# A change to a kernel

A Trainium2 kernel in raw Bass. Each change is traced through the code before it is run; then its result is given, and at the end why.

## The inputs

The reference program's inputs, by name, type and shape:

~~~text
L0_attn_x: float32 [16, 512, 256]
L0_attn_norm_w: float32 [256]
L0_attn_norm_b: float32 [256]
L0_attn_in_proj_w: float32 [1288, 256]
L0_attn_conv_w: float32 [768, 4]
L0_attn_conv_b: float32 [768]
L0_attn_dt_bias: float32 [8]
L0_attn_A_log: float32 [8]
L0_attn_D: float32 [8]
L0_attn_rms_w: float32 [512]
L0_attn_out_proj_w: float32 [256, 512]
L0_ffn_tile_sigs: float32 [8, 256]
L0_ffn_W: float32 [8, 256, 256]
L0_ffn_b: float32 [8, 256]
~~~

## The kernel

This version passes the check below. Parts that the changes do not touch are left out, as marked.

~~~python
import concourse.bass as bass
from concourse import mybir
from contextlib import ExitStack
import numpy as np
P = 128
SEQS, SEQ, DM = 16, 512, 256
TOK = SEQS * SEQ
NCH = TOK // P
CPS = SEQ // P
KT = DM // P
H, HD, NST = 8, 64, 128
DI = H * HD
ZT = DI // P
XT = (DI + 2 * NST) // P
DPROJ = 2 * DI + 2 * NST + H
TAPS = 4
E = 8
FT = NCH + E
FG = 8
WEIGHTS_REST, ROWS_REST = 2384 + 1536, 1024
EPS = 1e-5
WS = 64.0
PARTS = 3
def program(nc, x, norm_w, norm_b, in_proj_w, conv_w, conv_b, dt_bias, A_log, D, rms_w, out_proj_w,
            tile_sigs, ffn_W, ffn_b, out):
    fp32, fp16, bf16, i32 = mybir.dt.float32, mybir.dt.float16, mybir.dt.bfloat16, mybir.dt.int32
    ACT, ALU, AX = mybir.ActivationFunctionType, mybir.AluOpType, mybir.AxisListType
    xT_d = nc.dram_tensor("xT_scratch", (SEQS, P, 2 * KT * SEQ), fp16).ap()
    cs_d = nc.dram_tensor("cs_scratch", (PARTS * H, TOK), bf16).ap()
    sorted_d = nc.dram_tensor("sorted_scratch", (FT * P, DM), fp32).ap()
    gate_d = nc.dram_tensor("gate_scratch", (FT * P, DM), fp32).ap()
    x_g = x.rearrange("b (c p) d -> b p c d", p=P)
    out_g = out.rearrange("b (c p) d -> b p c d", p=P)
    ctx = ExitStack()
    with ctx:
        def sem(name):
            return ctx.enter_context(nc.semaphore(name))
        def sbuf(stack, name, shape, dt=fp32):
            return stack.enter_context(nc.sbuf_tensor(name, shape, dt))
        bankL = ctx.enter_context(nc.psum_tensor("bankL", [P, 2 * 512], fp32))
        bank = [ctx.enter_context(nc.psum_tensor(f"bank{i}", [P, 512], fp32)) for i in range(6)]
        ident = sbuf(ctx, "ident", [P, P])
        ident_b = sbuf(ctx, "ident_b", [P, P], bf16)
        wz = sbuf(ctx, "w_in", [P, 2, KT, DPROJ], fp16)
        wo = sbuf(ctx, "w_out", [P, 2, ZT, DM], fp16)
        zbias = sbuf(ctx, "zbias", [P, DI], fp16)
        pick = sbuf(ctx, "pick", [P, P], fp16)
        xbias = sbuf(ctx, "xbias", [P, XT])
        cw = sbuf(ctx, "cw", [P, XT, TAPS])
        cb = sbuf(ctx, "cb", [P, XT])
        D_bc = sbuf(ctx, "D_bc", [P, H])
        blk = sbuf(ctx, "blk", [PARTS * H, H, P], bf16)
        maskneg = sbuf(ctx, "maskneg", [P, P], bf16)
        norm_st = sbuf(ctx, "norm_st", [P, NCH, 2])
        dt_all = sbuf(ctx, "dt_all", [P, NCH, H])
        w_all = sbuf(ctx, "w_all", [P, NCH, H])
        ea_all = sbuf(ctx, "ea_all", [P, NCH, H])
        tot_all = sbuf(ctx, "tot_all", [P, NCH, H])
        pos_all = sbuf(ctx, "pos_all", [P, NCH], i32)
        epsc = sbuf(ctx, "epsc", [P, 1])
        mhalf = sbuf(ctx, "mhalf", [P, 8])
        low_stack, high_stack = ExitStack(), ExitStack()
        sd_all = sbuf(low_stack, "sd_all", [P, NCH, 2 * H])
        mhi = sbuf(low_stack, "mhi", [P, KT, 2 * H], fp16)
        mlo = sbuf(low_stack, "mlo", [P, KT, 2 * H], fp16)
        dtb = sbuf(low_stack, "dtb", [P, H])
        a_bc = sbuf(low_stack, "a_bc", [P, H])
        nwb = sbuf(low_stack, "nwb", [P, 2, KT])
        rev = sbuf(low_stack, "rev", [P, E])
        octal = sbuf(low_stack, "octal", [P, FG])
        tri = sbuf(low_stack, "tri", [P, P])
        suf = sbuf(low_stack, "suf", [P, P])
        ones = sbuf(low_stack, "ones", [P, P])
        ones_b = sbuf(low_stack, "ones_b", [P, P], bf16)
        stri_b = sbuf(low_stack, "stri_b", [P, P], bf16)
        zrow = sbuf(low_stack, "zrow", [P, DM * 4])
        xg = sbuf(low_stack, "xg", [P, 4, CPS, DM])
        w_stack = ExitStack()
        wrow = sbuf(w_stack, "wrow", [P, 11, DM])
        wT = sbuf(w_stack, "wT", [P, KT, DPROJ])
        worow = sbuf(w_stack, "worow", [P, KT, DI])
        wo32 = sbuf(w_stack, "wo32", [P, ZT, DM])
        rmsw = sbuf(w_stack, "rmsw", [P, ZT])
        sig = sbuf(w_stack, "sig", [P, DM])
        neg = sbuf(w_stack, "neg", [P, KT, E])
        nbrep = sbuf(w_stack, "nbrep", [P, KT, P])
        nw64 = sbuf(w_stack, "nw64", [P, KT])
        w_stack.close()
        p1_stack = ExitStack()
        x1g = sbuf(p1_stack, "x1g", [P, 2, CPS, DM])
        xTs = sbuf(p1_stack, "xTs", [P, 2, 2, KT, SEQ], fp16)
        bst = sbuf(p1_stack, "bst", [P, 2, CPS, 6])
        mv = sbuf(p1_stack, "mv", [P, 2, CPS, 2])
        var2 = sbuf(p1_stack, "var2", [P, 2, CPS, 2])
        rs2 = sbuf(p1_stack, "rs2", [P, 2, CPS, 2])
        p1_stack.close()
        t = [sbuf(low_stack, f"t{i}", [P, NCH * H]) for i in range(5)]
        csp = sbuf(low_stack, "csp", [P, NCH, PARTS * H], bf16)
        csT = sbuf(low_stack, "csT", [PARTS * H, TOK], bf16)
        rt = [sbuf(low_stack, f"rt{i}", [P, NCH * H]) for i in range(3)]
        ohb = sbuf(low_stack, "ohb", [P, NCH * E], bf16)
        keep = sbuf(low_stack, "keep", [P, E, NCH])
        sm = sbuf(low_stack, "sm", [P, 6, NCH])
        smi = sbuf(low_stack, "smi", [P, E], i32)
        tile_no = sbuf(low_stack, "tile_no", [P, FT])
        tmp_te = sbuf(low_stack, "tmp_te", [P, FT])
        wide_te = sbuf(low_stack, "wide_te", [P, FT // 2 * E])
        fstage = sbuf(low_stack, "fstage", [P, E, DM])
        fw = sbuf(high_stack, "ffn_w", [P, 2, KT, E, DM], fp16)
        fb = sbuf(high_stack, "ffn_b", [P, E, DM], fp16)
        te = sbuf(high_stack, "tile_expert", [P, FT // FG], i32)
        rows_stack = ExitStack()
        xn_all = sbuf(rows_stack, "xn_all", [P, NCH, DM])
        sx = sbuf(rows_stack, "sx", [P, 4, CPS, DM])
        idx = sbuf(rows_stack, "idx", [P, 4, CPS], i32)
        rows_stack.close()
        ft = sbuf(high_stack, "ffn_x", [P, FG, DM])
        fxT = sbuf(high_stack, "ffn_xT", [P, 4, 2, KT, P], fp16)
        gt = sbuf(high_stack, "ffn_gate", [P, 4, DM])
        high_stack.close()
        low_stack.close()
        xT = sbuf(ctx, "xT", [P, 2, 2, KT, SEQ], fp16)
        vraw = sbuf(ctx, "vraw", [P, XT, TAPS - 1 + SEQ])
        xc = sbuf(ctx, "xc", [P, 2, XT, SEQ])
        sz = sbuf(ctx, "sz", [P, 2, CPS, DI])
        y = sbuf(ctx, "y", [P, 2, DI])
        yo = sbuf(ctx, "yo", [P, DI])
        S = sbuf(ctx, "S", [P, DI])
        Sd = sbuf(ctx, "Sd", [P, DI])
        yT = sbuf(ctx, "yT", [P, 2, DI], fp16)
        yn = sbuf(ctx, "yn", [P, DI])
        ysq = sbuf(ctx, "ysq", [P, DI])
        xn = sbuf(ctx, "xn", [P, CPS, DM])
        ssq = sbuf(ctx, "ssq", [P, CPS])
        ms = sbuf(ctx, "ms", [P, CPS])
        rstd = sbuf(ctx, "rstd", [P, CPS])
        gidx = sbuf(ctx, "gidx", [P, 2, CPS], i32)
        sbuf(ctx, "expert_weights_rest", [P, WEIGHTS_REST])
        fo = sbuf(ctx, "fo", [P, 2, DM])
        gin = sbuf(ctx, "gin", [P, 2, CPS, DM])
        ob = sbuf(ctx, "ob", [P, CPS, DM])
        sbuf(ctx, "expert_rows_rest", [P, ROWS_REST])
        xin = sbuf(ctx, "xin", [P, 2, CPS, DM])
        csl = sbuf(ctx, "csl", [32, 2, SEQ], bf16)
        csr = sbuf(ctx, "csr", [32, 2, H, CPS, P], bf16)
        Em = sbuf(ctx, "Em", [P, 2, H, P])
        xsT = sbuf(ctx, "xsT", [P, 2, DI])
        Xdt = sbuf(ctx, "Xdt", [P, 2, DI])
        Xw = sbuf(ctx, "Xw", [P, 2, DI])
        xD = sbuf(ctx, "xD", [P, 2, DI])
        BT = sbuf(ctx, "BT", [P, NST])
        w_loaded, small_loaded, fw_loaded = sem("w_loaded"), sem("small_loaded"), [sem("fw_loaded0"), sem("fw_loaded1")]
        fb_loaded, fw_split, fstep, fw_ready, st_ready = (sem(n) for n in ("fb_loaded", "fw_split", "ffn_weight_step", "fw_ready", "st_ready"))
        xs_ready = sem("xs_ready")
        yT_lo, yn_ready = sem("yT_lo"), sem("yn_ready")
        te_ready, vraw_ready = sem("te_ready"), sem("vraw_ready")
        const_ready, pstep = sem("const_ready"), sem("pool_setup_step")
        wtr_done, wtr_evac = sem("wtr_done"), sem("wtr_evac")
        wlink, bias_mm, nb_ready = sem("setup_vector_step"), sem("bias_mm"), sem("nb_ready")
        setup_done, zero_written, z_ready = sem("setup_done"), sem("zero_written"), sem("zeros_ready")
        x_loaded = [sem(f"x_loaded{r}") for r in range(4)]
        aggr_go, scatter_go, gather_go = sem("aggr_go"), sem("scatter_go"), sem("gather_go")
        stats, aggr, var_ready, rs_ready, x1_ready, xn_ready = (
            sem(n) for n in ("stats_done", "aggr_done", "var_ready", "rs_ready", "x1_ready", "xn_ready"))
        T_done, hi_ready, lo_ready, sc_done, sd_ready = (sem(n) for n in ("T_done", "hi_ready", "lo_ready", "sc_done", "sd_ready"))
        xT_stored = [sem(f"xT_stored{r}") for r in range(2)]
        vstep, softexp_in, softexp_out, a_ready, cs_mm, cs_copied, exps_done = (sem(n) for n in (
            "vstep", "softexp_in", "softexp_out", "a_ready", "cs_mm", "cs_copied", "exps_done"))
        csp_ready, csT_done, csT_evac, cs_stored = (sem(n) for n in ("csp_ready", "csT_done", "csT_evac", "cs_stored"))
        oh_ready, rank_mm, pos_ready = (sem(n) for n in ("oh_ready", "rank_mm", "pos_ready"))
        sx_loaded = [sem(f"sx_loaded{r}") for r in range(4)]
        scattered = [sem(f"scattered{r}") for r in range(4)]
        ft_loaded = [sem(f"ft_loaded{r}") for r in range(FG)]
        fT_done, fhi, flo, fmm, fsilu = (sem(n) for n in ("fT_done", "ffn_hi", "ffn_lo", "ffn_mm", "ffn_silu"))
        g_stored = [sem(f"g_stored{r}") for r in range(4)]
        main_const = sem("main_const")
        xT_loaded = [sem(f"xT_loaded{b}") for b in range(2)]
        cs_loaded = [sem(f"cs_loaded{b}") for b in range(2)]
        xin_loaded = [sem(f"xin_loaded{b}") for b in range(2)]
        g_loaded = [sem(f"g_loaded{b}") for b in range(2)]
        inproj_done, inproj_evac, tap0, conv_step, xc_ready, sz_ready = (sem(n) for n in (
            "inproj_done", "inproj_evac", "tap0_ready", "conv_step", "xc_ready", "sz_ready"))
        xsT_done, xsT_evac, L_done, exp_done, B_done, B_evac, G_done = (sem(n) for n in (
            "xsT_done", "xsT_evac", "L_done", "exp_done", "B_done", "B_evac", "G_done"))
        yoff_done, yd_done, snew_done, yT_done, yT_hi, o_done = (sem(n) for n in (
            "yoff_done", "yd_done", "snew_done", "yT_done", "yT_hi", "o_done"))
        X_ready, M_ready, yo_ready, y_raw, S_ready, fin_step = (sem(n) for n in (
            "X_ready", "M_ready", "yo_ready", "y_raw", "S_ready", "fin_step"))
        Xw_ready, xD_ready, Sd_ready, yD_ready, gated, sq_done, ms_ready, rstd_ready, gidx_ready, xn_done = (sem(n) for n in (
            "Xw_ready", "xD_ready", "Sd_ready", "yD_ready", "gated", "sq_done", "ms_ready", "rstd_ready", "gidx_ready", "xn_done"))
        out_stored = sem("out_stored")
        NW = 11
        wcols = [(i * P, min(P, DPROJ - i * P)) for i in range(NW)]
        N_SMALL = 16 * 11
        f_in = lambda r: (bank[0], bank[1], bank[4], bank[5])[r % 4][:, 0:DM]
        f_out = lambda r: (bank[2][:, 0:DM], bank[3][:, 0:DM], bankL[:, 0:DM], bankL[:, 512:512 + DM])[r % 4]
        block = ctx.enter_context(nc.Block())
        @block.sync
        def _(sp):
            sp.dma_start(wrow[:, 0:10, :], in_proj_w[0:10 * P, :].rearrange("(m p) d -> p m d", p=P)).then_inc(w_loaded, 16)
            sp.dma_start(wrow[0:H, 10, :], in_proj_w[10 * P:DPROJ, :]).then_inc(w_loaded, 16)
            sp.dma_start(worow[:, :, :], out_proj_w.rearrange("(m p) c -> p m c", p=P)).then_inc(w_loaded, 16)
            sp.dma_start(sig[0:E, :], tile_sigs).then_inc(w_loaded, 16)
            with nc.allow_non_contiguous_dma(reason="small vectors by channel"):
                sp.dma_start(nwb[:, 0, :], norm_w.rearrange("(k p) -> p k", p=P)).then_inc(small_loaded, 16)
                sp.dma_start(nwb[:, 1, :], norm_b.rearrange("(k p) -> p k", p=P)).then_inc(small_loaded, 16)
                sp.dma_start(rmsw[:, :], rms_w.rearrange("(k p) -> p k", p=P)).then_inc(small_loaded, 16)
                sp.dma_start(cw[:, :, :], conv_w.rearrange("(m p) t -> p m t", p=P)).then_inc(small_loaded, 16)
                sp.dma_start(cb[:, :], conv_b.rearrange("(m p) -> p m", p=P)).then_inc(small_loaded, 16)
                sp.dma_start(dtb[:, :], dt_bias.partition_broadcast(P)).then_inc(small_loaded, 16)
                sp.dma_start(a_bc[:, :], A_log.partition_broadcast(P)).then_inc(small_loaded, 16)
                sp.dma_start(D_bc[:, :], D.partition_broadcast(P)).then_inc(small_loaded, 16)
            for r in range(4):
                sp.dma_start(xg[:, r, :, :], x_g[r]).then_inc(x_loaded[r], 16)
            sp.dma_start(fstage[:, :, :], ffn_W[:, 0:P, :].rearrange("e p d -> p e d")).then_inc(fw_loaded[0], 16)
            def zeros(n):
                sp.dma_start(sorted_d.rearrange("(n p c) d -> n p (c d)", p=P, c=4)[n], zrow[:, :]).then_inc(zero_written, 16)
            sp.wait_ge(z_ready, 1)
            def first_pass(q, more):
                for r in range(4):
                    j = 4 * q + r
                    sp.wait_ge(xn_ready, j + 1)
                    if more:
                        sp.dma_start(xg[:, r, :, :], x_g[j + 4]).then_inc(x_loaded[r], 16)
                    sp.wait_ge(lo_ready, j + 1)
                    sp.dma_start(xT_d[j], xTs[:, r % 2, :, :, :].rearrange("p a k t -> p (a k t)")).then_inc(xT_stored[r % 2], 16)
                    zeros(j)
            with sp.Fori(0, 3) as q:
                first_pass(q, True)
            first_pass(3, False)
            for n in range(SEQS, FT // 4):
                zeros(n)
            def rows(g, r, q):
                if q is not None:
                    sp.wait_ge(scattered[r], 16 * CPS * q)
                sp.dma_start(sx[:, r, :, :].rearrange("p c d -> p (c d)"),
                             xn_all[:, bass.ts(g, CPS), :].rearrange("p c d -> p (c d)")).then_inc(sx_loaded[r], 16)
                sp.dma_start(idx[:, r, :], pos_all[:, bass.ts(g, CPS)]).then_inc(sx_loaded[r], 16)
            sp.wait_ge(pos_ready, 1)
            for g in range(4):
                rows(g, g, None)
            with sp.Fori(1, SEQS // 4) as q:
                for r in range(4):
                    rows(4 * q + r, r, q)
            def load_rest(s, b):
                sp.dma_start(xin[:, b, :, :], x_g[s]).then_inc(xin_loaded[b], 16)
                src = cs_d.rearrange("r (s t) -> s r t", t=SEQ)[s]
                sp.dma_start(csl[0:PARTS * H, b, :], src).then_inc(cs_loaded[b], 16)
                sp.dma_start(csr[PARTS * H:PARTS * (H + 1), b, :, :, :].rearrange("o h c l -> o h (c l)"),
                             src.rearrange("(o h) t -> o h t", h=H)).then_inc(cs_loaded[b], 16)
            for r in range(4):
                sp.wait_ge(scattered[r], 16 * SEQS)
            for r in range(FG):
                sp.dma_start(ft[:, r, :], sorted_d[r * P:(r + 1) * P, :]).then_inc(ft_loaded[r], 16)
            def expert_io(q, more):
                for r in range(FG):
                    n = FG * q + r
                    if more:
                        sp.wait_ge(fT_done, n + 1)
                        sp.dma_start(ft[:, r, :], sorted_d.rearrange("(n p) d -> n p d", p=P)[n + FG]).then_inc(ft_loaded[r], 16)
                    sp.wait_ge(fsilu, n + 1)
                    sp.dma_start(gate_d.rearrange("(n p) d -> n p d", p=P)[n], gt[:, r % 4, :]).then_inc(g_stored[r % 4], 16)
# ... lines 263 to 269 left out
            def load_seq(s, b):
                sp.dma_start(xT[:, b, :, :, :].rearrange("p a k t -> p (a k t)"), xT_d[s]).then_inc(xT_loaded[b], 16)
            def main_io(s, b, first, last):
                if not last:
                    if not first:
                        sp.wait_ge(fin_step, 12 * s)
                    load_rest(s + 1, 1 - b)
                    sp.wait_ge(inproj_done, 10 * (s + 1))
                    if not isinstance(s, int) or s < SEQS - 2:
                        load_seq(s + 2, b)
                if not first:
                    sp.wait_ge(fin_step, 12 * s)
                    sp.dma_start(out_g[s - 1], ob[:, :, :]).then_inc(out_stored, 16)
# ... lines 283 to 293 left out
        def _(pool):
            steps = [0]
            def link(ins):
                steps[0] += 1
                ins.then_inc(pstep, 1)
                pool.wait_ge(pstep, steps[0])
# ... lines 300 to 334 left out
            def roots(q):
                for r in range(4):
                    pool.wait_ge(var_ready, 4 * q + r + 1)
                    pool.tensor_tensor(rs2[:, r % 2, :, :], var2[:, r % 2, :, :], mhalf[:, :].rearrange("p (c k) -> p c k", k=2), ALU.pow).then_inc(rs_ready, 1)
            with pool.Fori(0, 4) as q:
                roots(q)
# ... lines 341 to 344 left out
            def scatter(q):
                for r in range(4):
                    pool.wait_ge(sx_loaded[r], 32 * (q + 1))
                    pool.sem_inc(scatter_go, 1)
                    for c in range(CPS):
                        pool.indirect_dma_start(out=sorted_d, out_offset=bass.IndirectOffsetOnAxis(ap=idx[:, r, c:c + 1], axis=0),
                                                in_=sx[:, r, c, :], in_offset=None).then_inc(scattered[r], 16)
            pool.wait_ge(zero_written, 16 * (FT // 4))
# ... lines 353 to 357 left out
            def x_products(s, c):
                n = 4 * s + c
                hb = lambda a: a.unsqueeze(2).to_broadcast([P, H, HD])
                xs3 = xsT[:, c % 2, :].rearrange("p (h d) -> p h d", d=HD)
                pool.wait_ge(xsT_evac, n + 1)
                if c < CPS - 1:
                    pool.tensor_tensor(Xw[:, c % 2, :].rearrange("p (h d) -> p h d", d=HD), xs3, hb(w_of(w_all, n)), ALU.mult).then_inc(Xw_ready, 1)
                pool.tensor_tensor(xD[:, c % 2, :].rearrange("p (h d) -> p h d", d=HD), xs3, hb(D_bc[:, :]), ALU.mult).then_inc(xD_ready, 1)
                if c in (1, 2):
                    pool.wait_ge(S_ready, 3 * s + c)
                    pool.tensor_tensor(Sd[:, :].rearrange("p (h d) -> p h d", d=HD), S[:, :].rearrange("p (h d) -> p h d", d=HD),
                                       hb(w_of(tot_all, n)), ALU.mult).then_inc(Sd_ready, 1)
            def root(n, c):
                pool.wait_ge(sq_done, n + 1)
                pool.tensor_tensor(ms[:, c:c + 1], ssq[:, c:c + 1], epsc[:, :], ALU.add).then_inc(ms_ready, 1)
                pool.wait_ge(ms_ready, n + 1)
                pool.tensor_tensor(rstd[:, c:c + 1], ms[:, c:c + 1], mhalf[:, 0:1], ALU.pow).then_inc(rstd_ready, 1)
            def gather(s, b, chunks, fin):
                if chunks[0] == 0:
                    if fin is not None:
                        pool.wait_ge(fin_step, fin)
                    pool.tensor_copy(gidx[:, b, :], pos_all[:, bass.ts(s, CPS)]).then_inc(gidx_ready, 1)
                    pool.wait_ge(gidx_ready, s + 1)
                    pool.sem_inc(gather_go, 1)
                for c in chunks:
                    pool.indirect_dma_start(out=gin[:, b, c, :], out_offset=None, in_=gate_d,
                                            in_offset=bass.IndirectOffsetOnAxis(ap=gidx[:, b, c:c + 1], axis=0)).then_inc(g_loaded[b], 16)
            def main(s, b, first, more):
                for c in range(CPS):
# ... lines 387 to 393 left out
                    if c == 0:
                        pool.wait_ge(sz_ready, s + 1)
                    pool.tensor_tensor(y[:, c % 2, :], y[:, c % 2, :], sz[:, b, c, :], ALU.mult).then_inc(gated, 1)
                    if first and c == 0:
                        for r in range(4):
                            pool.wait_ge(g_stored[r], 16 * (FT // 4))
                        gather(0, 0, (0, 1, 2, 3), None)
                    if c < CPS - 1:
                        x_products(s, c + 1)
                    elif more:
                        x_products(s + 1, 0)
                    if more and c > 1:
                        gather(s + 1, 1 - b, ((0, 1), (2, 3))[c - 2], None if first else 12 * s)
            x_products(0, 0)
            main(0, 0, True, True)
            with pool.Fori(0, SEQS // 2 - 1) as p:
                main(2 * p + 1, 1, False, True)
                main(2 * p + 2, 0, False, True)
            main(SEQS - 1, 1, False, False)
            root(NCH - 1, CPS - 1)
        @block.scalar
        def _(act):
            n = 0
            for k in range(KT):
                for m, (c0, cn) in enumerate(wcols):
                    act.wait_ge(wtr_done, n + 1)
                    act.activation(wT[:, k, c0:c0 + cn], (bank[0], bank[1], bank[5])[n % 3][:, 0:cn], ACT.Copy).then_inc(wtr_evac, 1)
                    n += 1
            act.wait_ge(small_loaded, 16 * 8)
            for kc in range(ZT):
                act.wait_ge(wtr_done, n + 1)
                act.activation(wo32[:, kc, :], (bank[0], bank[1], bank[5])[n % 3][:, 0:DM], ACT.Identity, scale=rmsw[:, kc:kc + 1]).then_inc(wtr_evac, 1)
                n += 1
            act.wait_ge(wtr_done, n + 1)
            act.activation(neg[:, :, :], (bank[0], bank[1], bank[5])[n % 3][:, 0:KT * E].rearrange("p (k e) -> p k e", e=E), ACT.Copy).then_inc(wtr_evac, 1)
            act.activation(a_bc[:, :], a_bc[:, :], ACT.Exp).then_inc(setup_done, 1)
            def highs(q):
                for r in range(4):
                    j = 4 * q + r
                    act.wait_ge(T_done, j + 1)
                    act.wait_ge(xT_stored[r % 2], 16 * (2 * q + r // 2 + 1))
                    for k in range(KT):
                        act.activation(xTs[:, r % 2, 0, k, :], bank[2 * (r % 2) + k][:, :], ACT.Copy).then_inc(hi_ready, 1)
                    act.wait_ge(st_ready, j + 1)
                    for c in range(CPS):
                        last = act.activation(row_of(xn_all, 4 * j + c), xg[:, r, c, :], ACT.Identity, bias=st_of(norm_st, 4 * j + c, 1),
                                              scale=st_of(norm_st, 4 * j + c, 0))
                    last.then_inc(xn_ready, 1)
            act.sem_inc(xT_stored[0], 16)
            act.sem_inc(xT_stored[1], 16)
            with act.Fori(0, 4) as q:
                highs(q)
            act.wait_ge(softexp_in, 1)
            act.activation(t[1][:, :], t[1][:, :], ACT.Exp).then_inc(softexp_out, 1)
            act.wait_ge(cs_copied, 1)
            act.activation(ea_all[:, :, :].rearrange("p c h -> p (c h)"), t[2][:, :], ACT.Exp).then_inc(exps_done, 1)
            act.activation(tot_all[:, :, :].rearrange("p c h -> p (c h)"), bank[1][:, :], ACT.Exp).then_inc(exps_done, 1)
            act.activation(w_all[:, :, :].rearrange("p c h -> p (c h)"), bank[2][:, :], ACT.Exp).then_inc(exps_done, 1)
            act.wait_ge(csT_evac, 8)
            act.dma_start(cs_d, csT[:, :]).then_inc(cs_stored, 16)
            act.wait_ge(cs_stored, 16)
            act.wait_ge(zero_written, 16 * (FT // 4))
            for b in range(2):
                act.wait_ge(xT_stored[b], 16 * (SEQS // 2 + 1))
            for b in range(2):
                act.dma_start(xT[:, b, :, :, :].rearrange("p a k t -> p (a k t)"), xT_d[b]).then_inc(xT_loaded[b], 16)
            act.wait_ge(fw_split, 1)
            act.dma_start(fstage[:, :, :], ffn_W[:, P:2 * P, :].rearrange("e p d -> p e d")).then_inc(fw_loaded[1], 16)
            def evac(s, b, u, first):
                act.wait_ge(inproj_done, 10 * s + u + 1)
                if u < XT:
                    if not first:
                        act.wait_ge(conv_step, 18 * (s - 1) + 6 * (u // 2 + 1))
                    act.activation(vraw[:, u, TAPS - 1:], bank[u % 2][:, :], ACT.Identity, bias=xbias[:, u:u + 1], scale=1.0 / WS).then_inc(inproj_evac, 1)
                    act.wait_ge(inproj_evac, 10 * s + u + 1)
                    act.activation(xc[:, b, u, :], vraw[:, u, TAPS - 1:], ACT.Identity, bias=cb[:, u:u + 1],
                                   scale=cw[:, u, TAPS - 1:TAPS]).then_inc(tap0, 1)
                else:
                    act.activation(sz[:, b, u - XT, :], bank[u % 2][:, :], ACT.Copy, scale=1.0 / WS).then_inc(inproj_evac, 1)
            def silu_x(s, b):
                act.wait_ge(conv_step, 18 * s + 12)
                act.activation(xc[:, b, 0:ZT, :], xc[:, b, 0:ZT, :], ACT.Silu).then_inc(xs_ready, 1)
            def silu_BC(s, b):
                act.wait_ge(conv_step, 18 * (s + 1))
                act.activation(xc[:, b, ZT:, :], xc[:, b, ZT:, :], ACT.Silu).then_inc(xc_ready, 1)
            def silu_z(s, b):
                act.wait_ge(inproj_evac, 10 * (s + 1))
                act.activation(sz[:, b, :, :], sz[:, b, :, :], ACT.Silu).then_inc(sz_ready, 1)
# ... lines 482 to 491 left out
            def split_hi(n, r):
                act.wait_ge(fT_done, n + 1)
                act.activation(fxT[:, r % 4, 0, :, :], f_in(r).rearrange("p (k t) -> p k t", k=KT), ACT.Copy).then_inc(fhi, 1)
            def experts(q, more, first):
                for r in range(FG):
                    n = FG * q + r
                    if more or r < FG - 2:
                        split_hi(n + 2, (r + 2) % FG)
                    act.wait_ge(fmm, n + 1)
                    if not (first and r < 4):
                        act.wait_ge(g_stored[r % 4], 16 * (2 * q + r // 4))
                    act.activation(gt[:, r % 4, :], f_out(r), ACT.Silu, scale=1.0 / WS).then_inc(fsilu, 1)
            def exponential(n, c):
                act.wait_ge(L_done, n + 1)
                act.activation(Em[:, c % 2, :, :].rearrange("p h l -> p (h l)"), bankL[:, :], ACT.Exp).then_inc(exp_done, 1)
            def x_by_token(n, c):
                act.wait_ge(xsT_done, n + 1)
                act.activation(xsT[:, c % 2, :], bank[2][:, :], ACT.Copy).then_inc(xsT_evac, 1)
            def y_over_rms(n, c):
                act.wait_ge(rstd_ready, n + 1)
                act.activation(yn[:, :], y[:, c % 2, :], ACT.Identity, scale=rstd[:, c:c + 1]).then_inc(yn_ready, 1)
            def y_high(n):
                act.wait_ge(yT_done, n + 1)
                act.activation(yT[:, 0, :], bank[2][:, :], ACT.Copy).then_inc(yT_hi, 1)
# ... lines 516 to 524 left out
            def main(s, b, first, more, more2):
                for c in range(CPS):
# ... lines 527 to 548 left out
                    if c == 0:
                        act.wait_ge(xin_loaded[b], 8 * (s - b) + 16)
                    act.activation(xn[:, c, :], xin[:, b, c, :], ACT.Identity, bias=st_of(norm_st, n, 1), scale=st_of(norm_st, n, 0)).then_inc(xn_done, 1)
                    act.wait_ge(gated, n + 1)
                    act.activation(ysq[:, :], y[:, c % 2, :], ACT.Square, scale=float(DI ** -0.5), accum_out=ssq[:, c:c + 1]).then_inc(sq_done, 1)
                    if c == CPS - 2 and now:
                        silu_BC(s + 1, 1 - b)
# ... lines 556 to 567 left out
        def _(dve):
            steps = [0]
            def wl(ins):
                steps[0] += 1
                ins.then_inc(wlink, 1)
                dve.wait_ge(wlink, steps[0])
# ... lines 574 to 592 left out
            dve.wait_ge(bias_mm, 1)
            wl(nc.vector.tensor_copy(zbias[0:64, :], bank[2][0:64, :]))
            wl(nc.vector.tensor_tensor(zbias[32:64, :], bank[2][32:64, :], zbias[32:64, :], ALU.subtract))
            wl(nc.vector.tensor_copy(xbias[:, :], bank[3][:, 0:XT]))
            wl(nc.vector.scalar_tensor_tensor(dtb[:, :], bank[4][:, 0:H], 1.0 / WS, dtb[:, :], ALU.mult, ALU.add))
            dve.wait_ge(setup_done, 1)
            nc.vector.tensor_scalar(a_bc[:, :], a_bc[:, :], -1.0, None, ALU.mult).then_inc(setup_done, 1)
            def moments(r, q):
                dve.wait_ge(x_loaded[r], 16 * (q + 1))
                for c in range(CPS):
                    last = nc.vector.bn_stats(bst[:, r % 2, c, :], xg[:, r, c, :])
                last.then_inc(stats, 1)
            def low(j, r):
                dve.wait_ge(hi_ready, 2 * (j + 1))
                for k in range(KT):
                    last = nc.vector.tensor_tensor(xTs[:, r % 2, 1, k, :], bank[2 * (r % 2) + k][:, :], xTs[:, r % 2, 0, k, :], ALU.subtract)
                last.then_inc(lo_ready, 1)
            def scores(j, r):
                dve.wait_ge(sc_done, j + 1)
                nc.vector.tensor_copy(sd_all[:, bass.ts(j, CPS), :], bankL[:, (r % 2) * 512:(r % 2) * 512 + CPS * 2 * H].rearrange(
                    "p (c k) -> p c k", k=2 * H)).then_inc(sd_ready, 1)
            def norm(q, first, last_q):
                for r in range(4):
                    j = 4 * q + r
                    dve.wait_ge(stats, j + 1)
                    dve.sem_inc(aggr_go, 1)
                    for c in range(CPS):
                        last = nc.vector.bn_aggr(mv[:, r % 2, c, :], bst[:, r % 2, c, :])
                    last.then_inc(aggr, 1)
                    dve.wait_ge(aggr, j + 1)
                    nc.vector.tensor_scalar(var2[:, r % 2, :, 0:1], mv[:, r % 2, :, 1:2], EPS, None, ALU.add)
                    nc.vector.tensor_scalar(var2[:, r % 2, :, 1:2], mv[:, r % 2, :, 1:2], 1.0 + EPS, EPS * EPS, ALU.mult, ALU.add).then_inc(var_ready, 1)
                    if r < 3:
                        moments(r + 1, q)
                    elif not last_q:
                        moments(0, q + 1)
                    if not (first and r < 2):
                        scores(j - 2, r)
                    dve.wait_ge(rs_ready, j + 1)
                    for c in range(CPS):
                        last = nc.vector.tensor_scalar(x1g[:, r % 2, c, :], xg[:, r, c, :], mv[:, r % 2, c, 0:1], rs2[:, r % 2, c, 1:2], ALU.subtract, ALU.mult)
                    last.then_inc(x1_ready, 1)
                    nc.vector.tensor_copy(norm_st[:, bass.ts(j, CPS), 0:1], rs2[:, r % 2, :, 0:1])
                    nc.vector.scalar_tensor_tensor(norm_st[:, bass.ts(j, CPS), 1:2], mv[:, r % 2, :, 0:1], -1.0, rs2[:, r % 2, :, 0:1], ALU.mult, ALU.mult).then_inc(st_ready, 1)
                    if not (first and r == 0):
                        low(j - 1, (r - 1) % 4)
            moments(0, 0)
            norm(0, True, False)
            with dve.Fori(1, 3) as q:
                norm(q, False, False)
            norm(3, False, True)
            scores(SEQS - 2, 2)
            low(SEQS - 1, 3)
            scores(SEQS - 1, 3)
            vs = [0]
            def link(ins):
                vs[0] += 1
                ins.then_inc(vstep, 1)
                dve.wait_ge(vstep, vs[0])
            c3 = lambda a: a.rearrange("p (c h) -> p c h", h=H)
            bc = lambda a: a.unsqueeze(1).to_broadcast([P, NCH, H])
            dve.wait_ge(sd_ready, SEQS)
            sc = sd_all[:, :, 0:E]
            big = lambda a: a.unsqueeze(2).to_broadcast([P, NCH, E])
            link(nc.vector.tensor_reduce(sm[:, 0, :], sc, AX.X, ALU.max))
            link(nc.vector.tensor_tensor(c3(rt[0][:, :]), sc, big(sm[:, 0, :]), ALU.is_ge))
            link(nc.vector.tensor_tensor(c3(rt[0][:, :]), c3(rt[0][:, :]), bc(rev[:, :]), ALU.mult))
            link(nc.vector.tensor_reduce(sm[:, 1, :], c3(rt[0][:, :]), AX.X, ALU.max))
            nc.vector.tensor_tensor(c3(ohb[:, :]), c3(rt[0][:, :]), big(sm[:, 1, :]), ALU.is_equal).then_inc(oh_ready, 1)
            dve.wait_ge(rank_mm, 1)
            dve.wait_ge(const_ready, 3)
            e3 = lambda a: a.rearrange("p (e c) -> p e c", c=NCH)
            ec = lambda a: a.rearrange("p (c e) -> p e c", e=E)
            link(nc.vector.tensor_copy(e3(rt[1][:, :]), ec(bankL[:, 512:1024])))
            link(nc.vector.tensor_tensor_scan(rt[2][:, :], keep[:, :, :].rearrange("p e c -> p (e c)"), rt[1][:, :], 0.0, ALU.mult, ALU.add))
            link(nc.vector.tensor_tensor(rt[1][:, :], rt[2][:, :], rt[1][:, :], ALU.subtract))
            link(nc.vector.tensor_scalar(smi[:, :].unsqueeze(2), e3(rt[2][:, :])[:, :, NCH - 1:NCH], float(P - 1), None, ALU.add))
            link(nc.vector.tensor_scalar(smi[:, :], smi[:, :], 7, None, ALU.arith_shift_right))
            link(nc.vector.tensor_copy(sm[:, 2, 0:E], smi[:, :]))
            link(nc.vector.tensor_tensor_scan(sm[:, 3, 0:E], ones[:, 0:E], sm[:, 2, 0:E], 0.0, ALU.mult, ALU.add))
            link(nc.vector.tensor_tensor(sm[:, 2, 0:E], sm[:, 3, 0:E], sm[:, 2, 0:E], ALU.subtract))
            link(nc.vector.tensor_scalar(sm[:, 2, 0:E], sm[:, 2, 0:E], float(P), None, ALU.mult))
            link(nc.vector.tensor_tensor(c3(rt[0][:, :]), c3(bankL[:, 0:512]), e3(rt[1][:, :]).rearrange("p e c -> p c e"), ALU.add))
# ... lines 676 to 725 left out
            def fl(ins):
                fs[0] += 1
                ins.then_inc(fstep, 1)
                dve.wait_ge(fstep, fs[0])
# ... lines 730 to 734 left out
            def split_bias():
                dve.wait_ge(fb_loaded, 16)
                fl(nc.vector.tensor_scalar(f2(fb[0:64, :, :]), f2(fstage[0:64, :, :]), WS, None, ALU.mult))
                nc.vector.scalar_tensor_tensor(f2(fb[32:64, :, :]), f2(fstage[32:64, :, :]), WS, f2(fb[32:64, :, :]), ALU.mult, ALU.subtract).then_inc(fw_ready, 1)
            def conv(s, b, g, part):
                for tap, i in ((1, 0), (1, 1), (2, 0), (2, 1), (3, 0), (3, 1))[3 * part:3 * part + 3]:
                    m = 2 * g + i
                    if tap == 1:
                        dve.wait_ge(tap0, 6 * s + m + 1)
                    else:
                        dve.wait_ge(conv_step, 18 * s + 6 * g + 2 * (tap - 2) + i + 1)
                    nc.vector.scalar_tensor_tensor(xc[:, b, m, :], vraw[:, m, TAPS - 1 - tap:TAPS - 1 - tap + SEQ],
                                                   cw[:, m, TAPS - 1 - tap:TAPS - tap], xc[:, b, m, :], ALU.mult, ALU.add).then_inc(conv_step, 1)
# ... lines 748 to 757 left out
            def lows(q):
                for r in range(FG):
                    n = FG * q + r
                    dve.wait_ge(fhi, n + 1)
                    nc.vector.tensor_tensor(fxT[:, r % 4, 1, :, :], f_in(r).rearrange("p (k t) -> p k t", k=KT),
                                            fxT[:, r % 4, 0, :, :], ALU.subtract).then_inc(flo, 1)
            h3 = lambda a: a.rearrange("p (h d) -> p h d", d=HD)
            hb = lambda a: a.unsqueeze(2).to_broadcast([P, H, HD])
            def front(n, c):
                dve.wait_ge(exp_done, n + 1)
                dve.wait_ge(B_done, n + 1)
                nc.vector.scalar_tensor_tensor(Em[:, c % 2, :, :], Em[:, c % 2, :, :], 1.0, bank[3][:, 0:P].unsqueeze(1).to_broadcast([P, H, P]),
                                               ALU.min, ALU.mult).then_inc(M_ready, 1)
                dve.wait_ge(xsT_evac, n + 1)
                nc.vector.tensor_tensor(h3(Xdt[:, c % 2, :]), h3(xsT[:, c % 2, :]), hb(w_of(dt_all, n)), ALU.mult).then_inc(X_ready, 1)
                nc.vector.tensor_copy(BT[:, :], bank[3][:, P:2 * P]).then_inc(B_evac, 1)
# ... lines 774 to 797 left out
            def y_low(n):
                dve.wait_ge(yT_hi, n + 1)
                nc.vector.tensor_tensor(yT[:, 1, :], bank[2][:, :], yT[:, 0, :], ALU.subtract).then_inc(yT_lo, 1)
# ... lines 801 to 843 left out
        def _(pe):
# ... lines 845 to 851 left out
                        pe.wait_ge(wtr_evac, n - 2)
                    tr((bank[0], bank[1], bank[5])[n % 3][:, 0:cn], wrow[0:cn, m, k * P:(k + 1) * P], ident[0:cn, 0:cn]).then_inc(wtr_done, 1)
                    n += 1
            for kc in range(ZT):
                pe.wait_ge(wtr_evac, n - 2)
                for m in range(KT):
                    last = tr((bank[0], bank[1], bank[5])[n % 3][:, m * P:(m + 1) * P], worow[:, m, kc * P:(kc + 1) * P], ident[:, :])
                last.then_inc(wtr_done, 1)
                n += 1
            pe.wait_ge(wtr_evac, n - 2)
            for k in range(KT):
                last = tr((bank[0], bank[1], bank[5])[n % 3][:, k * E:(k + 1) * E], sig[0:E, k * P:(k + 1) * P], ident[0:E, 0:E])
            last.then_inc(wtr_done, 1)
            pe.wait_ge(nb_ready, 1)
            pe.wait_ge(wtr_evac, 2 * NW)
            for k in range(KT):
                mm(bank[2][:, :], nbrep[:, k, :], wT[:, k, 0:DI], start=(k == 0), stop=(k == KT - 1))
            for m in range(XT):
                for k in range(KT):
                    mm(bank[3][:, m:m + 1], wT[:, k, DI + m * P:DI + (m + 1) * P], nwb[:, 1, k:k + 1], start=(k == 0), stop=(k == KT - 1))
            for k in range(KT):
                last = mm(bank[4][:, 0:H], nbrep[:, k, :], wT[:, k, DPROJ - H:DPROJ], start=(k == 0), stop=(k == KT - 1))
            last.then_inc(bias_mm, 1)
            pe.wait_ge(setup_done, 2)
            def scores(j, r):
                pe.wait_ge(lo_ready, j + 1)
                for c in range(CPS):
                    o = (r % 2) * 512 + c * 2 * H
                    terms = [(xTs[:, r % 2, a, k, c * P:(c + 1) * P], w[:, k, :]) for k in range(KT) for a, w in ((0, mhi), (1, mhi), (0, mlo))]
                    for i, (lhs, rhs) in enumerate(terms):
                        last = mm(bankL[:, o:o + 2 * H], lhs, rhs, start=(i == 0), stop=(i == len(terms) - 1))
                last.then_inc(sc_done, 1)
            def first_pass(q, first):
                for r in range(4):
                    j = 4 * q + r
                    if not (first and r == 0):
                        scores(j - 1, (r - 1) % 4)
                    pe.wait_ge(x1_ready, j + 1)
                    for c in range(CPS):
                        for k in range(KT):
                            last = tr(bank[2 * (r % 2) + k][:, c * P:(c + 1) * P], x1g[:, r % 2, c, k * P:(k + 1) * P], ident[:, :])
                    last.then_inc(T_done, 1)
            first_pass(0, True)
            with pe.Fori(1, 4) as q:
                first_pass(q, False)
            scores(SEQS - 1, 3)
            pe.wait_ge(oh_ready, 1)
            mm(bankL[:, 0:512], stri_b[:, :], ohb[:, :], start=True, stop=True)
            mm(bankL[:, 512:1024], ones_b[:, :], ohb[:, :], start=True, stop=True).then_inc(rank_mm, 1)
            pe.wait_ge(a_ready, 1)
            for i, m in enumerate((tri, ones, suf)):
                last = mm(bank[i][:, :], m[:, :], t[0][:, :], start=True, stop=True)
            last.then_inc(cs_mm, 1)
            pe.wait_ge(csp_ready, 1)
            for g in range(8):
                if g >= 2:
                    pe.wait_ge(csT_evac, g - 1)
                for i in range(8):
                    last = tr(bank[3 + g % 2][0:PARTS * H, :].bitcast(bf16)[:, i * P:(i + 1) * P], csp[:, 8 * g + i, :], ident_b[:, :])
                last.then_inc(csT_done, 1)
            def in_proj(s, b, u, first):
                if u == 0:
                    pe.wait_ge(xT_loaded[b], 8 * (s - b) + 16)
                if not (first and u < 2):
                    pe.wait_ge(inproj_evac, 10 * s + u - 1)
                o = bank[u % 2][:, :]
                i = 0
                if u >= XT:
                    mm(o, pick[:, :], zbias[:, :], start=True, stop=False)
                for k in range(KT):
                    for a, w in ((0, 0), (1, 0), (0, 1)):
                        i += 1
                        if u < XT:
                            last = mm(o, wz[:, w, k, DI + u * P:DI + (u + 1) * P], xT[:, b, a, k, :], start=(i == 1), stop=(i == 3 * KT))
                        else:
                            c = u - XT
                            last = mm(o, xT[:, b, a, k, c * P:(c + 1) * P], wz[:, w, k, 0:DI], start=False, stop=(i == 3 * KT))
                last.then_inc(inproj_done, 1)
            pe.wait_ge(exps_done, 2)
# ... lines 931 to 936 left out
            def transposes(n, r, q):
                pe.wait_ge(ft_loaded[r], 16 * (q + 1))
                for k in range(KT):
                    last = tr(f_in(r)[:, k * P:(k + 1) * P], ft[:, r, k * P:(k + 1) * P], ident[:, :])
                last.then_inc(fT_done, 1)
            def experts(q, more, first):
                word = nc.tensor.value_load(te[0:1, bass.ds(q, 1)], min_val=0, max_val=E ** FG - 1)
                for r in range(FG):
                    n = FG * q + r
# ... lines 946 to 953 left out
                    o = f_out(r)
                    mm(o, pick[:, :], fb[:, bass.ds(e, 1), :].rearrange("p e d -> p (e d)"), start=True, stop=False)
                    terms = [(k, a, w) for k in range(KT) for a, w in ((0, 0), (1, 0), (0, 1))]
                    for i, (k, a, w) in enumerate(terms):
                        last = mm(o, fxT[:, r % 4, a, k, :], fw[:, w, k, bass.ds(e, 1), :].rearrange("p e d -> p (e d)"),
                                  start=False, stop=(i == len(terms) - 1))
                    last.then_inc(fmm, 1)
            def x_by_token(n, b, c, s, head):
                if c == 0:
                    pe.wait_ge(xs_ready, s + 1)
                if not head:
                    pe.wait_ge(xsT_evac, n)
                    if not (isinstance(n, int) and n < 3):
                        pe.wait_ge(yT_lo, n - 2)
                for k in range(ZT):
                    last = tr(bank[2][:, k * P:(k + 1) * P], xc[:, b, k, c * P:(c + 1) * P], ident[:, :])
                last.then_inc(xsT_done, 1)
            def decay(n, b, c, s, head):
                if not head:
                    pe.wait_ge(exp_done, n)
                if c == 0:
                    pe.wait_ge(cs_loaded[b], 16 * (s - b) + 32)
                for half in range(2):
                    hs = slice(half * 4, half * 4 + 4)
                    o = bankL[:, half * 512:(half + 1) * 512]
                    mm(o, csl[0:PARTS * H + PARTS, b, c * P:(c + 1) * P], csr[0:PARTS * H + PARTS, b, hs, c, :], start=True, stop=False)
                    last = mm(o, ident_b[:, :], maskneg[:, :].unsqueeze(1).to_broadcast([P, 4, P]), start=False, stop=True)
                last.then_inc(L_done, 1)
            def CB(n, b, c, s, head):
                tok = slice(c * P, (c + 1) * P)
                if c == 0:
                    pe.wait_ge(xc_ready, s + 1)
                if not head:
                    pe.wait_ge(B_evac, n)
                mm(bank[3][:, 0:P], xc[:, b, ZT, tok], xc[:, b, ZT + 1, tok], start=True, stop=True)
                tr(bank[3][:, P:2 * P], xc[:, b, ZT, tok], ident[:, :]).then_inc(B_done, 1)
# ... lines 990 to 1003 left out
            def y_by_channel(n):
                pe.wait_ge(yn_ready, n + 1)
                for k in range(ZT):
                    last = tr(bank[2][:, k * P:(k + 1) * P], yn[:, k * P:(k + 1) * P], ident[:, :])
                last.then_inc(yT_done, 1)
            def out_proj(n):
                pe.wait_ge(yT_lo, n + 1)
                terms = [(k, a, w) for k in range(ZT) for a, w in ((0, 0), (1, 0), (0, 1))]
                for i, (k, a, w) in enumerate(terms):
                    last = mm(bank[3][:, 2 * P:], yT[:, a, k * P:(k + 1) * P], wo[:, w, k, :], start=(i == 0), stop=(i == len(terms) - 1))
                last.then_inc(o_done, 1)
# ... lines 1015 to 1018 left out
                    def c_state():
                        pe.wait_ge(S_ready, 3 * s + c)
                        mm(bank[5][:, :], xc[:, b, ZT + 1, tok], S[:, :], start=True, stop=True).then_inc(yoff_done, 1)
# ... lines 1022 to 1077 left out
def units(c, b, first, more, more2):
    if c == CPS - 1:
        return [(2, b, u) for u in (0, 1)] if more2 else []
    return [(1, 1 - b, u) for u in ((2, 3, 4), (5, 6, 7), (8, 9))[c]] if more and not first else []
def first_chunk(first, c):
    return first and c == 0
def w_of(a, n):
    return a[:, bass.ds(n, 1), :].rearrange("p o h -> p (o h)") if not isinstance(n, int) else a[:, n, :]
def st_of(a, n, k):
    return a[:, bass.ds(n, 1), k:k + 1].rearrange("p o k -> p (o k)") if not isinstance(n, int) else a[:, n, k:k + 1]
def row_of(a, n):
    return a[:, bass.ds(n, 1), :].rearrange("p o d -> p (o d)") if not isinstance(n, int) else a[:, n, :]
_INS = ["L0_attn_x", "L0_attn_norm_w", "L0_attn_norm_b", "L0_attn_in_proj_w", "L0_attn_conv_w", "L0_attn_conv_b", "L0_attn_dt_bias",
        "L0_attn_A_log", "L0_attn_D", "L0_attn_rms_w", "L0_attn_out_proj_w", "L0_ffn_tile_sigs", "L0_ffn_W", "L0_ffn_b"]
def kernel(**inputs):
# ... lines 1093 to 1096 left out
    for name in _INS:
        a = np.ascontiguousarray(inputs[name])
        arrays[f"in_{name}"] = a
        args.append(nc.dram_tensor(f"in_{name}", a.shape, mybir.dt.from_np(a.dtype), kind="ExternalInput").ap())
    out = nc.dram_tensor("out_0", (SEQS, SEQ, DM), mybir.dt.float32, kind="ExternalOutput").ap()
# ... lines 1102 to 1105 left out
~~~

## The check

Each version is built for the chip and then run in the instruction-level simulator with its race detector on. The run must end, and the outputs must be finite and agree with the reference within bounds. A version can fail by a data race, a semaphore race, a deadlock, NaN or inf, wrong values, a read of memory that it has not written, or a refusal by the build. The simulator fills memory that was never written with NaN and refuses most reads of bytes that still belong to an earlier tile. The race detector takes semaphore waits and drains, with what follows from them, as order. Queue order serves between TensorE's matmuls and transposes, except in the row-tile case below; on another engine it does not order a compute instruction's write after an earlier compute instruction's read, whatever the distance. It also counts as data races, when nothing orders them, two engines on one PSUM bank and 32-partition quadrant, reads included; two matmuls from different row tiles of one tiling mode into one bank and quadrant; and two Pool instructions in which different Q7 cores both read or both write the same 16 partitions, the cores being counted from each operand's start partition. A wait on an engine's compute instruction covers its earlier compute instructions. Most reads of SBUF or PSUM bytes last written under another tensor's name are refused, padding included.

## Change 1, to the kernel above

~~~diff
--- before.py
+++ after.py
@@ -16,6 +16,7 @@
 TAPS = 4
 E = 8
 FT = NCH + E
+ACT_X1 = 2
 FG = 8
 WEIGHTS_REST, ROWS_REST = 2384 + 1536, 1024
 EPS = 1e-5
@@ -87,6 +88,7 @@
         nw64 = sbuf(w_stack, "nw64", [P, KT])
         w_stack.close()
         p1_stack = ExitStack()
+        nb1 = sbuf(p1_stack, "nb1", [P, 2, CPS, 1])
         x1g = sbuf(p1_stack, "x1g", [P, 2, CPS, DM])
         xTs = sbuf(p1_stack, "xTs", [P, 2, 2, KT, SEQ], fp16)
         bst = sbuf(p1_stack, "bst", [P, 2, CPS, 6])
@@ -151,7 +153,7 @@
         BT = sbuf(ctx, "BT", [P, NST])
         w_loaded, small_loaded, fw_loaded = sem("w_loaded"), sem("small_loaded"), [sem("fw_loaded0"), sem("fw_loaded1")]
         fb_loaded, fw_split, fstep, fw_ready, st_ready = (sem(n) for n in ("fb_loaded", "fw_split", "ffn_weight_step", "fw_ready", "st_ready"))
-        xs_ready = sem("xs_ready")
+        xs_ready, x1_ready_act = sem("xs_ready"), sem("x1_ready_act")
         yT_lo, yn_ready = sem("yT_lo"), sem("yn_ready")
         te_ready, vraw_ready = sem("te_ready"), sem("vraw_ready")
         const_ready, pstep = sem("const_ready"), sem("pool_setup_step")
@@ -220,6 +222,7 @@
                 for r in range(4):
                     j = 4 * q + r
                     sp.wait_ge(xn_ready, j + 1)
+                    sp.wait_ge(x1_ready, j + 1)
                     if more:
                         sp.dma_start(xg[:, r, :, :], x_g[j + 4]).then_inc(x_loaded[r], 16)
                     sp.wait_ge(lo_ready, j + 1)
@@ -430,15 +433,18 @@
             def highs(q):
                 for r in range(4):
                     j = 4 * q + r
+                    act.wait_ge(st_ready, j + 1)
+                    for c in range(CPS - ACT_X1, CPS):
+                        last = act.activation(x1g[:, r % 2, c, :], xg[:, r, c, :], ACT.Identity, bias=nb1[:, r % 2, c, :], scale=rs2[:, r % 2, c, 1:2])
+                    last.then_inc(x1_ready_act, 1)
+                    for c in range(CPS):
+                        last = act.activation(row_of(xn_all, 4 * j + c), xg[:, r, c, :], ACT.Identity, bias=st_of(norm_st, 4 * j + c, 1),
+                                              scale=st_of(norm_st, 4 * j + c, 0))
+                    last.then_inc(xn_ready, 1)
                     act.wait_ge(T_done, j + 1)
                     act.wait_ge(xT_stored[r % 2], 16 * (2 * q + r // 2 + 1))
                     for k in range(KT):
                         act.activation(xTs[:, r % 2, 0, k, :], bank[2 * (r % 2) + k][:, :], ACT.Copy).then_inc(hi_ready, 1)
-                    act.wait_ge(st_ready, j + 1)
-                    for c in range(CPS):
-                        last = act.activation(row_of(xn_all, 4 * j + c), xg[:, r, c, :], ACT.Identity, bias=st_of(norm_st, 4 * j + c, 1),
-                                              scale=st_of(norm_st, 4 * j + c, 0))
-                    last.then_inc(xn_ready, 1)
             act.sem_inc(xT_stored[0], 16)
             act.sem_inc(xT_stored[1], 16)
             with act.Fori(0, 4) as q:
@@ -629,11 +635,12 @@
                     if not (first and r < 2):
                         scores(j - 2, r)
                     dve.wait_ge(rs_ready, j + 1)
-                    for c in range(CPS):
+                    nc.vector.scalar_tensor_tensor(nb1[:, r % 2, :, :], mv[:, r % 2, :, 0:1], -1.0, rs2[:, r % 2, :, 1:2], ALU.mult, ALU.mult)
+                    nc.vector.tensor_copy(norm_st[:, bass.ts(j, CPS), 0:1], rs2[:, r % 2, :, 0:1])
+                    nc.vector.scalar_tensor_tensor(norm_st[:, bass.ts(j, CPS), 1:2], mv[:, r % 2, :, 0:1], -1.0, rs2[:, r % 2, :, 0:1], ALU.mult, ALU.mult).then_inc(st_ready, 1)
+                    for c in range(CPS - ACT_X1):
                         last = nc.vector.tensor_scalar(x1g[:, r % 2, c, :], xg[:, r, c, :], mv[:, r % 2, c, 0:1], rs2[:, r % 2, c, 1:2], ALU.subtract, ALU.mult)
                     last.then_inc(x1_ready, 1)
-                    nc.vector.tensor_copy(norm_st[:, bass.ts(j, CPS), 0:1], rs2[:, r % 2, :, 0:1])
-                    nc.vector.scalar_tensor_tensor(norm_st[:, bass.ts(j, CPS), 1:2], mv[:, r % 2, :, 0:1], -1.0, rs2[:, r % 2, :, 0:1], ALU.mult, ALU.mult).then_inc(st_ready, 1)
                     if not (first and r == 0):
                         low(j - 1, (r - 1) % 4)
             moments(0, 0)
@@ -888,6 +895,8 @@
                         scores(j - 1, (r - 1) % 4)
                     pe.wait_ge(x1_ready, j + 1)
                     for c in range(CPS):
+                        if c == CPS - ACT_X1:
+                            pe.wait_ge(x1_ready_act, j + 1)
                         for k in range(KT):
                             last = tr(bank[2 * (r % 2) + k][:, c * P:(c + 1) * P], x1g[:, r % 2, c, k * P:(k + 1) * P], ident[:, :])
                     last.then_inc(T_done, 1)
~~~

### Trace

1. The diff, hunk by hunk.
 - `ACT_X1 = 2` is a new constant.
 - `nb1` [P,2,CPS,1] fp32, 32 bytes per partition, becomes the first tensor of `p1_stack`, so `x1g` through `rs2` move up.
 - A new semaphore `x1_ready_act`.
 - SP `first_pass`: adds `sp.wait_ge(x1_ready, j + 1)` before the `xg` reload.
 - ACT `highs`: now waits `st_ready`, writes `x1g` chunks 2 and 3 from `xg`, `nb1`, `rs2`, then `xn_all`, and only then waits `T_done` and `xT_stored` and writes the high halves.
 - DVE `norm`: writes `nb1` and both columns of `norm_st` (incrementing `st_ready`) before `x1g` chunks 0 and 1.
 - PE `first_pass`: waits `x1_ready_act` before chunk 2.

2. Operands. `nb1[:, r % 2, c, :]` and `rs2[:, r % 2, c, 1:2]` are both [P,1] fp32 in SBUF, which the Trainium skill's ScalarE page allows as per-partition bias and scale. The DVE write has [P,4,1] for output and both tensor inputs, the form the `norm_st` line already has. Every operand starts at partition 0, so no quadrant mismatch arises. The algebra is `x*rs + (-mean*rs)`, equal to `(x-mean)*rs` up to fp32 rounding.

3. Does ACT see what it reads at trip j?
 - `nb1` is written before the instruction that increments `st_ready` on the same engine, and a wait covers earlier instructions.
 - `rs2` comes from Pool; DVE passed `dve.wait_ge(rs_ready, j + 1)` before that increment.
 - `xg` slot r was loaded before `moments`, where DVE waited `x_loaded[r]`.
 - At j=0, 6 and 15 the count awaited is 1, 7 and 16, and exactly that many increments follow the writes.
 
 All three inputs follow from `st_ready`.

4. Can DVE overwrite `nb1` slot 0 at j=2 while ACT still reads it for j=0? At the end of j=1, DVE runs `low(0, 0)`, which waits `hi_ready >= 2`. ACT increments `hi_ready` for j=0 after its `x1g` and `xn_all` activations. The same holds at j=6 (`low(4)` ran in j=5, `hi_ready >= 10`) and at j=15 (`low(13)`, 28). Closed by `hi_ready`, which the move of the high halves to the end of the trip makes sufficient.

5. `rs2` has a new reader, ACT. Pool writes the slot at j after `var_ready >= j + 1`, and DVE issues that increment in trip j, after `low(j-2)` in trip j-1. For j=2, Pool's write follows `var_ready` 3, which follows `hi_ready` 2, which follows ACT's read for j=0. DVE's own reads of trip j-2 also precede that increment. No overlap remains.

6. DVE against itself, where queue order does not order a write after a read. `bn_aggr` overwrites `mv` slot r%2 at j; the moved reads of trip j-2 include the new `nb1` line. Trip j opens with `dve.wait_ge(stats, j + 1)`, whose increment comes from `moments` issued in trip j-1, later than all of trip j-2. The wait covers the reads. The `nb1` rewrite is ordered after its previous write likewise. `var2` follows `rs_ready` of earlier trips.

7. `x1g` slot reuse.
 - ACT writes chunks 2 and 3 of slot r%2 at j without first waiting this trip's `T_done`. The last reader is PE's transposes of j-2. At the end of trip j-1 ACT waited `T_done >= j`, so even the transposes of j-1 are complete.
 - DVE writes chunks 0 and 1 after `low(j-2)`, whose `hi_ready` rests on `T_done >= j-1`, that is, through trip j-2.
 - PE reads chunks 0 and 1 after `x1_ready >= j+1` and chunks 2 and 3 after `x1_ready_act >= j+1`.
 
 Every chunk has exactly one writer and a matching wait.

8. `xg` reuse. SP reloads slot r for j+4 after `xn_ready` (ACT's `x1g` reads come earlier in its queue, and are covered) and after `x1_ready` (DVE's `bn_stats` and `tensor_scalar` reads). ACT no longer waits `T_done` before `xn_ready`, so the old indirect cover for DVE's reads is gone; the added wait replaces it.

9. PSUM banks 0 to 3 and `xTs`. PE's transposes at j reuse the banks of j-2; before them `scores(j-1)` waits `lo_ready >= j`, which implies that the ACT and DVE reads of j-2 are done. ACT still waits `T_done >= j+1` before it reads a bank and writes `xTs`, and `T_done` follows `scores(j-1)`, so the PE reads of that `xTs` slot (j-2) are past. The SP store of j-2 is awaited by the unchanged `xT_stored` count: 16 at j=0 and 1 from the seeds, 32 at j=2.

10. Is there a cycle? At j=0: DVE gives `st_ready` 1 and `x1_ready` 1 with no need of ACT's trip; ACT gives `x1_ready_act` 1 and `xn_ready` 1; PE gives `T_done` 1; ACT gives `hi_ready` 2. At j=1, DVE reaches `st_ready` 2 and `x1_ready` 2 before `low(0)`, then `lo_ready` 1 frees PE's `scores(0)`, then the transposes of j=1. A middle trip j=6 repeats this: ACT's x1 part needs only DVE trip 6; `low(5)` needs ACT trip 5. At j=15 DVE leaves the loop and `low(15)` needs `hi_ready` 32, which ACT gives after `T_done` 16. SP's load of j+1 is issued in its trip j-3, needing `lo_ready` only up to j-3. No cycle.

11. Aliasing after the 32-byte shift. `wrow` covers bytes 0 to 11264 of the region and `wT` to 21568. `nb1` is 0 to 32, `x1g` 32 to 8224, `xTs` 8224 to 16416, and the small tensors end at 16800. So `nb1` and `x1g` stay in `wrow`, `xTs` still spans `wrow` and `wT`, and the rest stay in `wT`. PE's last reads of those precede `bias_mm`, which DVE waits before `norm`; ACT's first `x1g` write inherits that through `st_ready`. Some setup lines are left out, but every order DVE held before its old `x1g` write is also held at the new `st_ready`. Each new tensor is written before it is read. The later `t`, `csp` and `csT` reuse follows `low(SEQS - 1, 3)`, which waits `hi_ready` 32 and so covers ACT's last `nb1`, `rs2` and `x1g` accesses. Growth of 32 bytes is inside a smaller overlay: `t`, `csp` and `csT` alone take 29696 bytes.

12. Could rounding change the routing? The scores come from `x1g`, and half the tokens now get a single-rounded `x*rs + bias`. The difference is a few fp32 ulps, like the error of the fp16 high/low split. A flip needs a near-exact tie; it is possible but unlikely.

13. Weighing. No race, cycle or illegal operand followed from the printed lines. The riskiest new access is ACT's read of `nb1` and `rs2` against their rewrite two trips later; `dve.wait_ge(hi_ready, 2 * (j + 1))` in `low` closes it because the high halves now come after those reads. The forecast is a pass, with the small remainder for omitted setup lines and routing ties.

Verdict before the run: it passes the check (chance of passing: 90 in 100).

### Result

The version passed the check.

## Why change 1 passed

A near version failed with a data race:

~~~text
RaceCondition: Single-core race (core 0)
WRITE(xg) without proper synchronization with prior op READ(xg) which is DVE instruction #37, but this WRITE is only synchronized with DVE instructions through #36. The current op is SDMA packets on HWDGE queue of SP (qSPDynamicHW) engines 0,1,2,3,4,5,6,7,8,9,10,11,12,13,14,15 (#17 on engine 0).
[cut]
~~~

From that version to this one:

~~~diff
--- before.py
+++ after.py
@@ -223,4 +223,5 @@
                     j = 4 * q + r
                     sp.wait_ge(xn_ready, j + 1)
+                    sp.wait_ge(x1_ready, j + 1)
                     if more:
                         sp.dma_start(xg[:, r, :, :], x_g[j + 4]).then_inc(x_loaded[r], 16)
~~~

The easiest place to break is the reload of `xg`, `sp.dma_start(xg[:, r, :, :], x_g[j + 4])`. The DVE `tensor_scalar` lines for chunks 0 and 1 read the same slot.

Before the change, `xn_ready` covered those reads twice. ACT passed `T_done` first, which follows `x1_ready`, and `st_ready` was incremented after the `x1g` reads. The change removes both covers: `st_ready` now comes ahead of the reads, and `xn_ready` comes ahead of ACT's `T_done` wait. From j=1 on, SP's `lo_ready` wait of the trip before still covers the reads, since `low(j - 1)` follows them in DVE's queue; the reload at j=0 is the one left open. The message fits: the SP write is ordered after DVE only through #36, likely the `norm_st` instruction that increments `st_ready`. The read #37 is likely the first `x1g` `tensor_scalar` after it.

The line the near version lacks, `sp.wait_ge(x1_ready, j + 1)`, waits on the last of those reads, and a wait covers the engine's earlier instructions. ACT's own `xg` reads precede `xn_ready`. The rule comes from the stated check and the message: a DMA's write must be ordered after a compute instruction's earlier read by a semaphore wait or drain.

The new reads of `nb1` and `rs2` are held by `dve.wait_ge(hi_ready, 2 * (j + 1))`, since the high halves now follow them in ACT's queue.

The trace in hindsight. Step 8 decided it: it found the old cover for DVE's `xg` reads gone and named the added wait as the replacement. It cited only the `T_done` move; the earlier `st_ready` removes the other cover. Step 13 ranked `nb1` and `rs2` as riskiest, while the near run failed on `xg`. The pass settles step 12's doubt about routing for the tested inputs, and step 11's reliance on left-out setup lines for the simulator. Whether the missing wait corrupts data on a chip is not run.

To carry over. When an increment such as `st_ready` or `xn_ready` is moved earlier, list every reader that downstream waits covered through it, and check that each overwrite of those bytes, such as a DMA reload, still waits for the last read.
